# A change to a kernel

A Trainium2 kernel in raw Bass. Each change is traced through the code before it is run; then its result is given, and at the end why.

## The inputs

The reference program's inputs, by name, type and shape:

~~~text
L0_attn_x: float32 [4, 1024, 256]
L0_attn_Wq: float32 [256, 256]
L0_attn_Wk: float32 [256, 256]
L0_attn_Wv: float32 [256, 256]
L0_ffn_theta: float32 [256, 256]
L0_ffn_phi: float32 [256, 256]
L0_ffn_theta_noise: float32 [256, 256]
L0_ffn_phi_noise: float32 [256, 256]
L1_attn_w_qkv: float32 [3, 16, 16, 256]
L1_attn_w_o: float32 [256, 256]
L1_ffn_w1_w: float32 [1024, 256]
L1_ffn_w1_s: float32 [1024]
L1_ffn_w2_w: float32 [1024, 256]
L1_ffn_w2_s: float32 [1024]
L1_ffn_h1_w: float32 [1024, 1024]
L1_ffn_h1_s: float32 [1024]
L1_ffn_h2_w: float32 [1024, 1024]
L1_ffn_h2_s: float32 [1024]
L1_ffn_w3_w: float32 [256, 1024]
L1_ffn_w3_s: float32 [256]
~~~

## The kernel

This version passes the check below. Parts that the changes do not touch are left out, as marked.

~~~python
from contextlib import ExitStack
import concourse.bass as bass
import numpy as np
from concourse import mybir
B, S, D = 4, 1024, 256
HID = 1024
H, DK = 16, 16
P = 128
BANK = 512
KC = D // P
HC = HID // P
ST = S // P
HALF = 4
# ... lines 14 to 37 left out
NS = len(STEPS)
NSTEPS1 = B * ST
LEAD = NS + 5
# ... lines 41 to 52 left out
HEADS = [(pair, side) for pair in range(2) for side in range(2)]
# ... lines 54 to 59 left out
class Waits:
    def __init__(self, e):
        self.e, self.met = e, {}
    def wait_ge(self, sem, value):
        if value > self.met.get(sem.name, 0):
            self.met[sem.name] = value
            self.e.wait_ge(sem, value)
class Ring:
    def __init__(self, banks):
        self.banks, self.turn, self.holder, self.bank, self.before = list(banks), 0, {}, {}, {}
    def take(self, unit):
        b = self.banks[self.turn % len(self.banks)]
        self.turn += 1
        self.bank[unit], self.before[unit], self.holder[b] = b, self.holder.get(b), unit
GROUPS = {kind: group for group, kinds in (
    ("moments", "stats1 ostats1 stats3 ostats3 stats3t stats4 ostats4"),
    ("moments2", "stats2 ostats2"),
    ("applied", "apply1 oapply1 apply3 oapply3 apply3t apply4 oapply4"),
    ("added", "add3 add4"), ("tr", "tr2 tr3 tr4"), ("tr lo", "trlo2 trlo3 trlo4"), ("split", "trsplit3 qksplit3 otrsplit3"), ("qk", "qk1 qk3"),
    ("val", "val1 val3")) for kind in kinds.split()}
PIECES = [(name, c, n) for name, chunks, n in (("w1", KC, 1), ("w2", KC, 1), ("h1", HC, 1), ("h2", HC, 1), ("w3", HC, HC // 2))
# ... lines 81 to 112 stand in the diff
        return ([("val1", b, t) for t in range(0, ST, 2)] + [("qk1", b, half, c) for half in range(2) for c in range(KC)])
    vals = project(0)[:ST // 2]
    out += vals[:1] + [("fold1", 0), ("fold1", 1)] + vals[1:] + project(0)[ST // 2:] + [("apply1", 1, 0)]
    trig = [u for n in range(2) for u in (("trigload", n), *[("trig", n, k) for k in range(3)])] + [("sines",), ("centre",), ("waves",)]
    rnd = list(range(len(PIECES)))
    loads = list(range(len(PIECES)))
    for b in range(B):
        side = [[] for _ in range(ST)]
        if b + 1 < B:
            n = b + 1
            p = project(n)
            side = [[("tr1", n, 0, 0), ("tr1", n, 0, 1), ("stats1", n, 1), p[4]], [p[5], ("apply1", n, 1)],
                    [("tr1", n, 1, 0), ("tr1", n, 1, 1)], [p[0]], [p[6]], [p[1], p[7]], [p[2]], [p[3]]]
        if b + 2 < B:
            side[ST - 2].append(("stats1", b + 2, 0))
# ... lines 128 to 160 stand in the diff
    return out
def settle2(n):
    return [("root2", n), ("ostats2", n), ("oinv2", n), ("oapply2", n), ("add2", n)]
def order_third():
    def pre(b, half):
        return [("load3", b, half), ("begin stats3", b, half), ("stats3", b, half), ("apply3", b, half, 0),
                ("apply3", b, half, 1), ("tr3", b, half, 0), ("tr3", b, half, 1)]
    def proj(b, half):
        return [("qk3", b, half, m, c) for m in range(2) for c in range(KC)] + [("val3", b, half, t) for t in (0, 2)]
    follow = {"tr3": "trsplit3", "qk3": "qksplit3", "unturn3": "attn3", "otr3": "otrsplit3", "putmax3": "sendmax3"}
    out, late = [("begin3",)], []
    plan = {}
    def at(steps, units):
        for step, unit in zip(steps, units, strict=True):
            plan.setdefault(step, []).append(unit)
    total = STEPS3
    at([-LEAD + k for k in (0, 1, 3, 4, 5)], settle2(2 * B - 1))
    at([-LEAD + 5], [("ones3", 3)])
    for g in range(B * G):
        s0 = g * NS
        if g > 1:
            at([max(s0 - (36 if g % G else 25), -LEAD)], [("stack3", g, None)])
# ... lines 183 to 199 left out
    for s in range(-LEAD, total + 18):
        step = []
        steps.append(step)
        products, units, ahead = [], [], divmod(s + LEAD, NS) if s + LEAD < total else None
# ... lines 204 to 214 left out
        finish, late = late, []
# ... lines 216 to 226 left out
def order_third_and_fourth():
# ... lines 228 to 245 left out
    side = ahead(1)
    for layer in range(2):
        for half in range(2):
            for c in range(HC):
                if rest:
                    units = rest.pop(0)
# ... lines 252 to 256 left out
            out += side.pop(0)
    out += [u for oc in range(GRP) for u in (("silu4", 1, oc), ("gate4", 1, oc))]
    for n in range(1, 2 * B):
        more = n + 1 < 2 * B
        if more:
            out.append(("xload4", n + 1))
# ... lines 263 to 266 left out
        side = ahead(n + 1) if more else [[], [], [], []]
        side = [side[0], side[1] + outs[:1], side[2] + outs[1:], []]
        for layer in range(2):
            for half in range(2):
                out.append(("dense4", n, layer, half))
                out += side.pop(0)
# ... lines 273 to 276 left out
def sandwich(nc, x_in, wq0, wk0, wv0, theta, phi, theta_n, phi_n, wqkvT, woT, w1T, w2T, h1T, h2T,
             w3T, s1, s2, sh1, sh2, s3, out):
    ctx = ExitStack()
    with ctx:
        orders = {"first": order_first(), "fourth": order_third_and_fourth()}
        count, at, of_kind = {}, {}, {}
        for name in orders:
            for unit in orders[name]:
                group = GROUPS.get(unit[0], unit[0])
# ... lines 286 to 292 stand in the diff
        ring, ring4, pairs3 = Ring(range(4, 8)), Ring(range(4)), Ring((0, 2))
        for unit in orders["first"]:
            if unit[0] in hands_back and unit[0] != "exps1":
                ring.take(unit)
        pairs3.holder = {0: ("exps1", B - 1, ST - 2), 2: ("exps1", B - 1, ST - 1)}
        seventh = ring.holder[7]
        for unit in orders["fourth"]:
            if unit[0] == "begin3":
                ring.banks, ring.turn = [4, 5, 6], 0
            elif unit[0] == "max3":
                pairs3.take(unit)
            elif unit[0] == "scales4":
                ring4.holder = {bank: pairs3.holder[bank // 2 * 2] for bank in range(4)}
            elif unit[0] == "end3":
                ring4.holder.update({**{bank: ring.holder[bank] for bank in (4, 5, 6)}, 7: ("keep3", B * G - 1, 1)})
                ring4.banks = list(range(8))
            elif unit[0] == "dense4" and unit[1] or unit[0] == "part4" and unit[4] == 0:
                for k in range(GRP):
                    ring4.take(("dense4", *unit[1:4], k))
            elif unit[0] in ("tr4", "tsilu4", "silu4", "gate4", "last4", "ends4"):
                ring4.take(unit)
            elif unit[0] in hands_back and unit[0] not in ("dense4", "keep3"):
                ring.take(unit)
        last_st3 = {s: max((("st3", s, *head) for head in HEADS), key=at.get) for s in range(B * G * NS)}
# ... lines 317 to 320 left out
        splits = [u for u in orders["fourth"] if u[0] in ("tr3", "qk3", "otr3") and (u[0] == "otr3" or u[1])]
# ... lines 322 to 333 left out
        def done(engine, *unit):
            return sem(f"{engine} {GROUPS.get(unit[0], unit[0])}"), at[unit]
        def nth(engine, kind, n):
            if n >= 0 and kind in GROUPS:
                return done(engine, *of_kind[kind][n])
            return sem(f"{engine} {GROUPS.get(kind, kind)}"), max(n + 1, 0)
        def mark(engine, kind):
            return sem(f"{engine} {GROUPS.get(kind, kind)}"), 1
        def back(ring, unit):
            return freed(ring.before[unit])
# ... lines 344 to 365 left out
        psum = ctx.enter_context(nc.psum_tensor("psum", [P, 8, BANK], f32))
# ... lines 367 to 369 left out
        one = sb(ctx, "one", [P, 1])
        minus_mean = sb(ctx, "minus_mean", [P, P])
        flag = sb(ctx, "flag", [1, 1], i32)
# ... lines 373 to 382 left out
        with ExitStack() as ph:
            x = sb(ph, "x", [P, NT, D])
            trig = [sb(ph, "trig_hi", [P, KC, 2 * D], f32r), sb(ph, "trig_lo", [P, KC, 2 * D], f32r)]
# ... lines 386 to 389 left out
            cnt = sb(ph, "cnt", [P, 1])
            y1 = sb(ph, "y1", [P, 2, HALF, D])
# ... lines 392 to 394 left out
            pT = [sb(ph, f"pT_{k}", [P, ST, P], f32r) for k in ("hi", "lo")]
            raw1 = sb(ph, "raw", [P, 4, PIECE])
            nb, den, rden = [sb(ph, name, [P, 2]) for name in ("nb0", "den0", "rden0")]
# ... lines 398 to 407 left out
        angles, noise, turns = [raw1[:, 0, :], raw1[:, 1, :]], raw1[:, 2, :], raw1[:, 3, :]
# ... lines 409 to 499 left out
        def weight_loads(e, w, f):
            def load(name):
                e.dma_start(f.W[name][:, :, :], rows(weights[name])).then_inc(sem(f"load {name}"), 16)
            def wfirst4():
                for g in range((B - 1) * G, B * G):
                    wait_stacked(w, g)
                w.wait_ge(*done("pe", "val3", B - 1, 1, 2))
# ... lines 507 to 515 left out
        def tensor(e):
            w = Waits(e)
            def mm3(o, terms, start=True, stop=True):
                ops = [p for (lh, ll), (rh, rl) in terms for p in ((lh, rh), (lh, rl), (ll, rh))]
                for n, (l, r) in enumerate(ops):
                    m = e.matmul(o, l, r, start=start and n == 0, stop=stop and n == len(ops) - 1)
                return m
# ... lines 523 to 525 left out
            def tr1(b, h, c):
                u = ("tr1", b, h, c)
                bank = ring.bank[u]
                w.wait_ge(*back(ring, u))
# ... lines 530 to 533 left out
                m.then_inc(*mark("pe", "tr1"))
            def fold1(c):
                u = ("fold1", c)
                w.wait_ge(*done("dve", "weights1"))
                w.wait_ge(*back(ring, u))
                mm3(psum[:, ring.bank[u], 0:D],
                    [((w0[0][0][:, k, c * P:(c + 1) * P], w0[0][1][:, k, c * P:(c + 1) * P]), (w0[1][0][:, k, :], w0[1][1][:, k, :]))
                     for k in range(KC)]).then_inc(*mark("pe", "fold1"))
            def qk1(b, h, c):
                u, X = ("qk1", b, h, c), xT1[b % 2]
                w.wait_ge(*done("dve", "fold1", 1))
                w.wait_ge(*back(ring, u))
                w.wait_ge(*done("dve", "tr1", b, h, 1))
                cols = slice(h * BANK, (h + 1) * BANK)
                mm3(psum[:, ring.bank[u], :],
                    [((wm[0][:, k, c * P:(c + 1) * P], wm[1][:, k, c * P:(c + 1) * P]),
                      (X[0][:, k, cols], X[1][:, k, cols])) for k in range(KC)]).then_inc(*mark("pe", "qk1"))
            def val1(b, t):
# ... lines 552 to 554 left out
                w.wait_ge(*back(ring, u))
                w.wait_ge(*done("dve", "tr1", b, 1, 1))
                for n in range(2):
                    tok = slice((t + n) * P, (t + n + 1) * P)
                    m = mm3(psum[:, bank, n * D:(n + 1) * D], [((X[0][:, k, tok], X[1][:, k, tok]),
                                                                (w0[2][0][:, k, :], w0[2][1][:, k, :])) for k in range(KC)])
                m.then_inc(*mark("pe", "val1"))
            def scores1(b, i):
                n, Q, K = b * ST + i, qT[b % 2], xT1[b % 2]
                pair = (2 * (n % 2), 2 * (n % 2) + 1)
                w.wait_ge(*nth("act", "exps1", n - 2))
                w.wait_ge(*done("dve", "val1", b, ST - 2))
                w.wait_ge(*done("dve", "qk1", b, 1, 1))
                tok, w_all = slice(i * P, (i + 1) * P), (i + 1) * P
                for c0 in range(0, w_all, BANK):
                    cols = slice(c0, min(c0 + BANK, w_all))
                    mm3(psum[:, pair[c0 // BANK], 0:cols.stop - c0],
# ... lines 572 to 574 left out
                e.matmul(psum[:, pair[i * P // BANK], d:d + P], ident16[:, :], tri16[:, :], start=False,
                         stop=True).then_inc(*mark("pe", "scores1"))
            def turn1(b, i, g):
                u = ("turn1", b, i, g)
                bank, k = ring.bank[u], (b * ST + i) % 2
                w.wait_ge(*done("act", "exps1", b, i))
                w.wait_ge(*back(ring, u))
                for j in range(min(4, i + 1 - 4 * g)):
                    m = turn(bank, j, prob[:, k, (4 * g + j) * P:(4 * g + j + 1) * P])
                m.then_inc(*mark("pe", "turn1"))
# ... lines 585 to 594 stand in the diff
                for n, ang in enumerate(angles):
                    w.wait_ge(*nth("act", "sines", n))
                    for c in range(KC):
                        m = e.matmul(psum[:, ring.bank[u], n * D:(n + 1) * D], minus_mean[:, :], ang[:, c * D:(c + 1) * D],
                                     start=c == 0, stop=c == KC - 1)
                m.then_inc(*mark("pe", "centre"))
            def tr2(n, c):
                u = ("tr2", n, c)
                bank = ring.bank[u]
                w.wait_ge(*back(ring, u))
                w.wait_ge(*done("dve", "add1", n // 2, n % 2))
                for t in range(HALF):
                    m = turn(bank, t, x[:, n * HALF + t, c * P:(c + 1) * P])
                m.then_inc(*mark("pe", "tr2"))
            def tile2(n, t):
                u = ("tile2", n, t)
                T, tok = xT2, slice(t * P, (t + 1) * P)
                w.wait_ge(*back(ring, u))
                w.wait_ge(*done("dve", "waves"))
# ... lines 614 to 623 stand in the diff
                w.wait_ge(*back(ring, u))
                w.wait_ge(*done("dve", "apply3", b, h, 1))
                for t in range(HALF):
                    m = turn(bank, t, shared[:, t, c * P:(c + 1) * P])
                m.then_inc(*mark("pe", "tr3"))
            def qk3(b, h, m, c):
                u = ("qk3", b, h, m, c)
                w.wait_ge(*done("dve", "weights3"))
                w.wait_ge(*back(ring, u))
                w.wait_ge(*split_done("tr3", b, h, 1))
                o = m * D + c * P
                mm3(psum[:, ring.bank[u], :], [((wa[0][:, k, o:o + P], wa[1][:, k, o:o + P]), (xT3[0][:, k, :], xT3[1][:, k, :]))
                                                for k in range(KC)]).then_inc(*mark("pe", "qk3"))
            def val3(b, h, t):
                u = ("val3", b, h, t)
                w.wait_ge(*back(ring, u))
                w.wait_ge(*split_done("tr3", b, h, 1))
                for n in range(2):
                    tok = slice((t + n) * P, (t + n + 1) * P)
                    m = mm3(psum[:, ring.bank[u], n * D:(n + 1) * D],
                            [((xT3[0][:, k, tok], xT3[1][:, k, tok]), (wa[0][:, k, 2 * D:], wa[1][:, k, 2 * D:])) for k in range(KC)])
                m.then_inc(*mark("pe", "val3"))
            def rows_of(side, n):
                return slice(64 * side, 64 * side + n)
            def score3(g, n, pair, side):
                u, (i, k0, width), r = ("max3", g, n, pair), MAXBLOCKS[n], rows_of(side, KM)
                wait_stacked(w, g)
                w.wait_ge(*back(pairs3, u))
                e.matmul(psum[:, pairs3.bank[u] + side, 0:width], Qs[g % NST][r, pair, i * P:(i + 1) * P],
                         Ks[g % NST][r, pair, k0:k0 + width], start=True, stop=True).then_inc(*mark("pe", "score3"))
            def putmax3(g):
                u = ("putmax3", g)
                w.wait_ge(*back(ring, u))
# ... lines 657 to 659 left out
            def st3(s, pair, side):
# ... lines 661 to 667 left out
                w.wait_ge(*back(ring, u))
                e.matmul(psum[:, ring.bank[u], 0:width], Ks[g % NST][r, pair, j * P:(j + 1) * P],
                         Qs[g % NST][r, pair, q0:q0 + width], start=True, stop=True).then_inc(*mark("pe", "st3"))
            def pv3(s):
# ... lines 672 to 675 left out
                if j == 0:
# ... lines 677 to 680 left out
                    w.wait_ge(*done("act", "val3", b, 1, 2))
                w.wait_ge(*(done("pool", "mask3", s) if j * P >= c * BANK else done("act", *last_st3[s])))
                for pair, side in HEADS:
                    head, ct = 8 * pair + 2 * gl + side, 2 * pair + side
                    m = e.matmul(psum[32 * ct:32 * ct + VB, 7, BANK - width:BANK], va[b % 2][:, j, head * VW:head * VW + VB],
                                 pr[:, 2 * (s % 3) + pair, side, 0:width], start=j == 0, stop=j == 4 * c + 3)
                m.then_inc(*mark("pe", "pv3"))
            def unturn3(g, c):
                u = ("unturn3", g, c)
                w.wait_ge(*back(ring, u))
# ... lines 691 to 694 left out
            def otr3(b, h, t):
                u = ("otr3", b, h, t)
                w.wait_ge(*back(ring, u))
# ... lines 698 to 700 left out
                        m = turn(ring.bank[u], 2 * c + n, attn[:, HALF * h + t + n, c * P:(c + 1) * P])
                m.then_inc(*mark("pe", "otr3"))
            def wo3(b, h, t):
                u = ("wo3", b, h, t)
                w.wait_ge(*back(ring, u))
                w.wait_ge(*done("pool", "otrsplit3", b, h, t))
                for n in range(2):
                    tok = slice(n * P, (n + 1) * P)
                    m = mm3(psum[:, ring.bank[u], n * D:(n + 1) * D], [((aT[0][:, k, tok], aT[1][:, k, tok]), (wo[0][:, k, :], wo[1][:, k, :]))
# ... lines 710 to 716 stand in the diff
                split = "dve trlo4" if f.fast else "act tr4"
                def ready4(*unit):
                    engine, _, kind = split.partition(" ")
                    return done(engine, kind, *unit)
                def tr4(n, c):
                    u = ("tr4", n, c)
                    w.wait_ge(*back(ring4, u))
                    w.wait_ge(*(done("dve", "apply4", n) if n else done("dve", "apply3t")))
                    for t in range(HALF):
                        m = turn(ring4.bank[u], t, shared[:, t, c * P:(c + 1) * P])
                    m.then_inc(*mark("pe", "tr4"))
                def gated(kind, name, n, oc):
                    u = (kind, n, oc)
                    w.wait_ge(sem(f"load {name}"), 16)
                    w.wait_ge(*back(ring4, u))
                    bank, cols, last = ring4.bank[u], slice(oc * P, (oc + 1) * P), (KC - 1, len(f.parts) - 1)
                    for c in range(KC):
                        w.wait_ge(*ready4(n, c))
                        for k, xT in enumerate(f.xT):
# ... lines 736 to 747 left out
                def part4(n, layer, half, c):
# ... lines 749 to 752 left out
                    for q, oc in enumerate(ocs):
                        u = ("dense4", n, layer, half, q)
                        if c == 0:
                            w.wait_ge(*back(ring4, u))
# ... lines 757 to 764 left out
                def last4(n, t):
# ... lines 766 to 768 left out
                    w.wait_ge(*back(ring4, u))
# ... lines 770 to 775 left out
                def ends4(t):
# ... lines 777 to 779 left out
                    for tt in range(HALF):
                        w.wait_ge(*back(ring4, ("ends4", tt)))
# ... lines 782 to 793 left out
        def scalar(e):
# ... lines 795 to 800 left out
            def tr1(b, h, c):
                w.wait_ge(*done("pe", "tr1", b, h, c))
                if b > 1:
                    w.wait_ge(*done("pe", "scores1", b - 2, ST - 1))
                e.activation(xT1[b % 2][0][:, c, h * BANK:(h + 1) * BANK], psum[:, ring.bank["tr1", b, h, c], :],
                             ACT.Copy).then_inc(*mark("act", "tr1"))
            def fold1(c):
                w.wait_ge(*done("pe", "fold1", c))
                e.activation(wm[0][:, c, :], psum[:, ring.bank["fold1", c], 0:D], ACT.Copy, scale=-SC0).then_inc(*mark("act", "fold1"))
            def qk1(b, h, c):
                w.wait_ge(*done("pe", "qk1", b, h, c))
                if b > 1:
                    w.wait_ge(*done("pe", "scores1", b - 2, ST - 1))
                e.activation(qT[b % 2][0][:, c, h * BANK:(h + 1) * BANK], psum[:, ring.bank["qk1", b, h, c], :],
                             ACT.Copy).then_inc(*mark("act", "qk1"))
            def val1(b, t):
                w.wait_ge(*done("pe", "val1", b, t))
                if b > 1:
                    w.wait_ge(*done("pe", "weigh1", b - 2, ST - 1))
                e.activation(v1[b % 2][0][:, t:t + 2, :], psum[:, ring.bank["val1", b, t], :].rearrange("p (t d) -> p t d", t=2),
                             ACT.Copy).then_inc(*mark("act", "val1"))
            def exps1(b, i):
                n = b * ST + i
                k, w_all = n % 2, (i + 1) * P
                w.wait_ge(*done("dve", "scores1", b, i))
                if n > 1:
                    pb, pi = divmod(n - 2, ST)
                    w.wait_ge(*done("pe", "turn1", pb, pi, pi // 4))
                    w.wait_ge(*done("dve", "rden1", pb, pi))
                e.activation(prob[:, k, 0:w_all], psum[:, 2 * k:2 * k + 2, :].rearrange("p a n -> p (a n)")[:, 0:w_all], ACT.Exp,
                             bias=nb[:, k:k + 1], scale=-1.0, accum_out=den[:, k:k + 1]).then_inc(*mark("act", "exps1"))
            def turn1(b, i, g):
                n, kk = b * ST + i, min(4, i + 1 - 4 * g)
                w.wait_ge(*done("pe", "turn1", b, i, g))
                w.wait_ge(*nth("pe", "weigh1", n - 1))
# ... lines 836 to 842 stand in the diff
                if b:
                    w.wait_ge(*done("dve", "add1", b - 1, half))
# ... lines 845 to 851 stand in the diff
                    e.activation(ang, ang, ACT.Sin).then_inc(*mark("act", "sines"))
            def waves():
                w.wait_ge(*done("dve", "centre"))
                for n, ang in enumerate(angles):
                    e.activation(trig[0][:, :, n * D:(n + 1) * D], ang.rearrange("p (c d) -> p c d", c=KC),
                                 ACT.Copy).then_inc(*mark("act", "waves"))
            def weighed(n):
                piece = pieces1[n % 2]
                w.wait_ge(sem(f"rload {n % 2}"), 16 * (n // 2 + 1))
                e.activation(piece, piece.bitcast(u16).rearrange("p (n k) -> p n k", k=2)[:, :, 0], ACT.Copy,
                             accum_out=changed[:, n:n + 1]).then_inc(*mark("act", "weighed"))
            def tr2(n, c):
                w.wait_ge(*done("pe", "tr2", n, c))
                w.wait_ge(*(done("pe", "tile2", n - 1, HALF - 1) if n else done("pe", "fold1", KC - 1)))
                e.activation(xT2[0][:, c, :], psum[:, ring.bank["tr2", n, c], :], ACT.Copy).then_inc(*mark("act", "tr2"))
            def tile2(n, t):
                w.wait_ge(*done("pe", "tile2", n, t))
                w.wait_ge(*nth("dve", "power2", n * HALF + t - 2))
                w.wait_ge(*done("pool", "stats2", n))
                e.activation(sq[:, t % 2, :], psum[:, ring.bank["tile2", n, t], :], ACT.Square,
                             scale=moments["in2"][3][:, t:t + 1]).then_inc(*mark("act", "tile2"))
# ... lines 873 to 881 left out
            def weights3():
                for name, hi, raw in (("wqkv", wa[0], raw_wa), ("wo", wo[0], raw_wo)):
                    w.wait_ge(sem(f"load {name}"), 16)
                    e.activation(hi[:, :, :], raw, ACT.Copy).then_inc(*mark("act", "weights3"))
            def tr3(b, h, c):
                bank = ring.bank["tr3", b, h, c]
                w.wait_ge(*done("pe", "tr3", b, h, c))
# ... lines 889 to 891 left out
                else:
                    dst = xT3[0][:, c, :]
                    if h:
                        w.wait_ge(*done("pe", "val3", 0, 0, 2))
                e.activation(dst, psum[:, bank, :], ACT.Copy).then_inc(*mark("act", "tr3"))
            def qk3(b, h, m, c):
                w.wait_ge(*done("pe", "qk3", b, h, m, c))
# ... lines 899 to 901 left out
                else:
                    w.wait_ge(*done("pe", "scores1", B - 1, ST - 1))
                    w.wait_ge(*done("act", "weighed", len(PIECES) - 1))
                    dst = nat[m][0][:, c, h * BANK:(h + 1) * BANK]
                e.activation(dst, psum[:, ring.bank["qk3", b, h, m, c], :], ACT.Copy).then_inc(*mark("act", "qk3"))
            def val3(b, h, t):
                bank = ring.bank["val3", b, h, t]
                w.wait_ge(*done("pe", "val3", b, h, t))
# ... lines 910 to 916 left out
                m.then_inc(*mark("act", "val3"))
            def heads(ap, width):
                return ap.rearrange("p (h w) -> p h w", w=width)
            def putmax3(g):
# ... lines 921 to 923 left out
                e.activation(mT[0][:, :], psum[0:4 * ST, ring.bank["putmax3", g], 0:P], ACT.Copy, scale=-1.0).then_inc(*mark("act", "putmax3"))
            def st3(s, pair, side):
# ... lines 926 to 928 left out
                w.wait_ge(*done("pe", "st3", s, pair, side))
                w.wait_ge(*nth("pe", "pv3", s - 3))
                e.activation(pr[:, 2 * (s % 3) + pair, side, 0:width], psum[:, ring.bank["st3", s, pair, side], 0:width], ACT.Exp,
                             scale=SC1).then_inc(*mark("act", "st3"))
            def otr3(b, h, t):
                dst, free = raw_of(("otr3", b, h, t))
                w.wait_ge(*done("pe", "otr3", b, h, t))
                w.wait_ge(*free)
                e.activation(dst, psum[:, ring.bank["otr3", b, h, t], :], ACT.Copy).then_inc(*mark("act", "otr3"))
            def wo3(b, h, t):
                w.wait_ge(*done("pe", "wo3", b, h, t))
                e.activation(y3[:, h, t:t + 2, :], psum[:, ring.bank["wo3", b, h, t], :].rearrange("p (t d) -> p t d", t=2),
# ... lines 941 to 947 stand in the diff
                turns_ = {"raw": 0}
                def hidden_free(i, n, layer):
                    if layer == 0:
                        return nth("pe", "last4", HALF * (n - 1) - 1) if n > 1 else (sem("start"), 0)
                    if layer == 1:
                        return nth("pe", "last4", HALF * n - 1) if n else (sem("start"), 0)
                    return nth("pe", "dense4", (2 * n + 1) * HC - 1)
                def tr4(n, c):
# ... lines 956 to 961 left out
                def tsilu4(n, oc):
                    w.wait_ge(*done("pe", "tsilu4", n, oc))
                    w.wait_ge(*mark("dve", "scales4"))
                    w.wait_ge(*nth("dve", "gate4", n * HC + oc - 2))
                    e.activation(f.sil[:, oc % 2, :], psum[:, ring4.bank["tsilu4", n, oc], :], ACT.Tanh,
                                 scale=f.sc["s1/2"][:, oc:oc + 1]).then_inc(*mark("act", "tsilu4"))
                def silu4(n, oc):
                    w.wait_ge(sem("load scales"), 16 * 5)
                    w.wait_ge(*done("pe", "silu4", n, oc))
                    w.wait_ge(*nth("dve", "gate4", n * HC + oc - 2))
                    e.activation(f.sil[:, oc % 2, :], psum[:, ring4.bank["silu4", n, oc], :], ACT.Silu,
                                 scale=f.sc["s1"][:, oc:oc + 1]).then_inc(*mark("act", "silu4"))
# ... lines 974 to 980 left out
                def dense4(n, layer, half):
                    i = (n + layer) % 2
                    for q in range(GRP):
# ... lines 984 to 987 left out
                        w.wait_ge(*nth("pe", "dense4", nr))
                        if f.fast:
# ... lines 990 to 992 left out
                            e.activation(f.raw[:, k, :], psum[:, bank, :], ACT.Gelu,
                                         scale=f.sc[("h1", "h2")[layer]][:, oc:oc + 1]).then_inc(*mark("act", "dense4"))
                            w.wait_ge(*nth("act", "dense4", nr))
                            w.wait_ge(*hidden_free(1 - i, n, layer + 1))
                            e.activation(f.hid[1 - i][0][:, oc, :], f.raw[:, k, :], ACT.Copy).then_inc(*mark("act", "dense4 hi"))
                        else:
                            w.wait_ge(*hidden_free(1 - i, n, layer + 1))
                            e.activation(f.hid[1 - i][0][:, oc, :], psum[:, bank, :], ACT.Gelu,
                                         scale=f.sc[("h1", "h2")[layer]][:, oc:oc + 1]).then_inc(*mark("act", "dense4"))
                def endapply4():
                    _, _, _, rstd, term = moments["out"]
                    w.wait_ge(*mark("dve", "endstats4"))
                    for t in (2, 3):
                        e.activation(f.y[:, t, :], f.y[:, t, :], ACT.Identity, bias=term[:, t:t + 1],
                                     scale=rstd[:, t:t + 1]).then_inc(*mark("act", "endapply4"))
# ... lines 1008 to 1011 left out
        for unit in orders["fourth"]:
# ... lines 1013 to 1016 left out
        def raw_free(turn):
            return nth("dve", *raw_turns[turn - 2]) if turn > 1 else (sem("start"), 0)
# ... lines 1019 to 1029 left out
        def vector(e):
# ... lines 1031 to 1043 left out
            def guess(way, kind):
                _, mv, var, rstd, term = moments[way]
                w.wait_ge(*own.last())
                e.tensor_scalar(var[:, :], mv[:, :, 1], EPS, None, ALU.add).then_inc(*own.up())
# ... lines 1048 to 1050 left out
                e.tensor_scalar(rstd[:, :].bitcast(i32), term[:, :].bitcast(i32), -1.0, RSQRT_GUESS, ALU.mult,
                                ALU.add).then_inc(*mark("dve", kind))
# ... lines 1053 to 1071 left out
            def apply1(b, h):
# ... lines 1073 to 1075 left out
                if not apart and b:
                    w.wait_ge(*done("pe", "tr1", *((b, 0) if h else (b - 1, 1) if b > 1 else (0, 0)), 1))
                normalise(way, x_tiles(b, h), lambda t: dst[:, t, :]).then_inc(*mark("dve", "apply1"))
            def weights1():
                for n in range(3):
                    w.wait_ge(sem(f"load w0{n}"), 16)
                    w.wait_ge(*nth("act", "weights1", n))
                    m = e.tensor_tensor(w0[n][1][:, :, :], raw_w0[n], plain(w0[n][0][:, :, :]), ALU.subtract)
                m.then_inc(*mark("dve", "weights1"))
            def tr1(b, h, c):
                w.wait_ge(*done("act", "tr1", b, h, c))
                cols = slice(h * BANK, (h + 1) * BANK)
                low("tr1", xT1[b % 2][1][:, c, cols], psum[:, ring.bank["tr1", b, h, c], :], xT1[b % 2][0][:, c, cols])
            def fold1(c):
                w.wait_ge(*done("act", "fold1", c))
                e.scalar_tensor_tensor(wm[1][:, c, :], psum[:, ring.bank["fold1", c], 0:D], -SC0, plain(wm[0][:, c, :]), ALU.mult,
                                       ALU.subtract).then_inc(*mark("dve", "fold1"))
            def qk1(b, h, c):
                w.wait_ge(*done("act", "qk1", b, h, c))
                cols, T = slice(h * BANK, (h + 1) * BANK), qT[b % 2]
                low("qk1", T[1][:, c, cols], psum[:, ring.bank["qk1", b, h, c], :], T[0][:, c, cols])
            def val1(b, t):
                w.wait_ge(*done("act", "val1", b, t))
                V = v1[b % 2]
                low("val1", V[1][:, t:t + 2, :], psum[:, ring.bank["val1", b, t], :].rearrange("p (t d) -> p t d", t=2),
                    V[0][:, t:t + 2, :])
            def scores1(b, i):
                n = b * ST + i
                k, w_all = n % 2, (i + 1) * P
                w.wait_ge(*done("pe", "scores1", b, i))
                w.wait_ge(*nth("act", "exps1", n - 2))
                e.tensor_reduce(nb[:, k:k + 1], psum[:, 2 * k:2 * k + 2, :].rearrange("p a n -> p (a n)")[:, 0:w_all], AX.X,
                                ALU.min).then_inc(*mark("dve", "scores1"))
            def rden1(b, i):
# ... lines 1110 to 1116 stand in the diff
                w.wait_ge(*done("act", "turn1", b, i, g))
# ... lines 1118 to 1124 stand in the diff
            def oapply1(b, h):
                w.wait_ge(*done("pool", "ostats1", b, h))
                normalise("out", lambda t: y1[:, h, t, :], lambda t: y1[:, h, t, :]).then_inc(*mark("dve", "oapply1"))
            def trig_part(n, k):
                ang = angles[n]
                quarter, shift = (0.25, float(np.pi / 2)) if n == 0 else (0.0, 0.0)
                w.wait_ge(sem("load trig"), 32 * (n + 1))
                if k == 0:
                    e.tensor_tensor(ang, ang, noise, ALU.add).then_inc(*own.up())
                    w.wait_ge(*own.last())
                    e.tensor_scalar(turns, ang, 1 / TWO_PI, quarter, ALU.mult, ALU.add).then_inc(*own.up())
                    w.wait_ge(*own.last())
                    m = e.tensor_scalar(turns, turns, ROUND, None, ALU.add)
                elif k == 1:
                    w.wait_ge(*done("dve", "trig", n, 0))
                    e.tensor_scalar(turns, turns, -ROUND, None, ALU.add).then_inc(*own.up())
                    w.wait_ge(*own.last())
                    e.scalar_tensor_tensor(ang, turns, -C1, ang, ALU.mult, ALU.add).then_inc(*own.up())
                    w.wait_ge(*own.last())
                    m = e.scalar_tensor_tensor(ang, turns, -C2, ang, ALU.mult, ALU.add)
                else:
                    w.wait_ge(*done("dve", "trig", n, 1))
                    e.scalar_tensor_tensor(ang, turns, -C3, ang, ALU.mult, ALU.add).then_inc(*own.up())
                    w.wait_ge(*own.last())
                    e.tensor_scalar(ang, ang, shift, PI_BELOW, ALU.add, ALU.min).then_inc(*own.up())
                    w.wait_ge(*own.last())
                    m = e.tensor_scalar(ang, ang, -PI_BELOW, None, ALU.max)
                m.then_inc(*mark("dve", "trig"))
            def centre():
                w.wait_ge(*done("pe", "centre"))
# ... lines 1155 to 1158 left out
                m.then_inc(*mark("dve", "centre"))
            def waves():
                for n, ang in enumerate(angles):
                    w.wait_ge(*nth("act", "waves", n))
                    m = e.tensor_tensor(trig[1][:, :, n * D:(n + 1) * D], ang.rearrange("p (c d) -> p c d", c=KC),
                                        plain(trig[0][:, :, n * D:(n + 1) * D]), ALU.subtract)
                m.then_inc(*mark("dve", "waves"))
            def add1(b, h):
                w.wait_ge(*done("dve", "oapply1", b, h))
                rows_ = x[:, b * ST + HALF * h:b * ST + HALF * (h + 1), :]
                e.tensor_tensor(rows_, rows_, y1[:, h, :, :], ALU.add).then_inc(*mark("dve", "add1"))
            def stats2(n):
                w.wait_ge(*done("dve", "add1", n // 2, n % 2))
                if n:
                    w.wait_ge(*done("act", "tile2", n - 1, HALF - 1))
                moments_of("in2", x_tiles(n // 2, n % 2)).then_inc(*own.up())
                guess("in2", "stats2")
            def trlo2(n, c):
                w.wait_ge(*done("act", "tr2", n, c))
                low("trlo2", xT2[1][:, c, :], psum[:, ring.bank["tr2", n, c], :], xT2[0][:, c, :])
            def power2(n, t):
                w.wait_ge(*done("act", "tile2", n, t))
                if n > 1:
                    w.wait_ge(*done("dve", "add2", n - 2))
                e.tensor_tensor(pw[:, n % 2, t, :], sq[:, t % 2, 0:D], sq[:, t % 2, D:2 * D], ALU.add).then_inc(*mark("dve", "power2"))
# ... lines 1184 to 1189 left out
            def oinv2(n):
                _, mv, _, rstd, term = moments["out2"]
                w.wait_ge(*done("pool", "ostats2", n))
                e.scalar_tensor_tensor(term[:, :], mv[:, :, 0], -1.0, rstd[:, :], ALU.mult, ALU.mult).then_inc(*mark("dve", "oinv2"))
            def add2(n):
                w.wait_ge(*done("act", "oapply2", n))
                rows_ = x[:, n * HALF:(n + 1) * HALF, :]
                e.tensor_tensor(rows_, rows_, pw[:, n % 2, :, :], ALU.add).then_inc(*mark("dve", "add2"))
            def verdict():
# ... lines 1199 to 1206 stand in the diff
                    e.tensor_tensor(parts[1][:, :, :], raw, plain(parts[0][:, :, :]), ALU.subtract).then_inc(*own.up())
                w.wait_ge(*own.last())
                e.nop().then_inc(*mark("dve", "weights3"))
            def later3():
                w.wait_ge(*done("pe", "weigh1", B - 1, ST - 1))
                e.memset(later[:, 0:BANK - P], 0.0).then_inc(*own.up())
                e.tensor_scalar(later[:, BANK - P:], tri16[:, :], -1.0, None, ALU.mult).then_inc(*own.up())
                w.wait_ge(*own.last())
                e.nop().then_inc(*mark("dve", "later3"))
            def input3(b, h):
                return (lambda t: shared[:, t, :]) if b else x_tiles(b, h)
            def begin_stats3(b, h):
# ... lines 1219 to 1222 left out
                w.wait_ge(*(done("dve", "apply3", *((b, 0) if h else (b - 1, 1)), 1) if (b, h) != (0, 0) else done("dve", "apply1", B - 1, 1)))
                moments_of("in", input3(b, h), range(2))
            def stats3(b, h):
                moments_of("in", input3(b, h), range(2, 4)).then_inc(*own.up())
                guess("in", "stats3")
            def apply3(b, h, part):
                w.wait_ge(*done("pool", "stats3", b, h))
                if b == 0:
                    w.wait_ge(*(done("pe", "tr3", 0, 0, KC - 1) if h else done("pe", "tr1", B - 1, 1, 1)))
                normalise("in", input3(b, h), lambda t: shared[:, t, :], range(2 * part, 2 * part + 2)).then_inc(*mark("dve", "apply3"))
            def trlo3(b, h, c):
                w.wait_ge(*done("act", "tr3", b, h, c))
                low("trlo3", xT3[1][:, c, :], psum[:, ring.bank["tr3", b, h, c], :], xT3[0][:, c, :])
            def qklo3(b, h, m, c):
                w.wait_ge(*done("act", "qk3", b, h, m, c))
                cols = slice(h * BANK, (h + 1) * BANK)
                low("qklo3", nat[m][1][:, c, cols], psum[:, ring.bank["qk3", b, h, m, c], :], nat[m][0][:, c, cols])
            def max3(g, n, pair):
                bank, (i, k0, width) = pairs3.bank["max3", g, n, pair], MAXBLOCKS[n]
                w.wait_ge(*nth("pe", "putmax3", g - 2))
# ... lines 1243 to 1245 left out
                else:
                    w.wait_ge(*done("dve", "later3"))
                    w.wait_ge(*nth("dve", "max3", at["max3", g, n, pair] - 3))
                    for side in range(2):
                        w.wait_ge(*done("pe", "score3", g, n, pair, side))
# ... lines 1251 to 1263 left out
            def keep3(g, c):
                w.wait_ge(*done("pe", "pv3", g * NS + (3 if c == 0 else NS - 1)))
                w.wait_ge(*nth("pe", "unturn3", at["keep3", g, c] - 2))
                e.tensor_copy(oT[:, :], psum[:, 7, :]).then_inc(*mark("dve", "keep3"))
            def attn3(g, c):
# ... lines 1269 to 1274 left out
                if b:
                    w.wait_ge(*nth("pool", "add3", 2 * (b - 1) + c))
                else:
                    w.wait_ge(*done("dve", "weights3"))
# ... lines 1279 to 1422 left out
        def gpsimd(e):
# ... lines 1424 to 1447 left out
            def add(kind, dst, y, *ready):
# ... lines 1449 to 1451 left out
            def ones3(k):
# ... lines 1453 to 1462 left out
            def stats3(b, h):
# ... lines 1464 to 1499 left out
            def stack3(g, half):
# ... lines 1501 to 1520 left out
        def sync(e):
# ... lines 1522 to 1535 left out
            def rload(n):
# ... lines 1537 to 1557 left out
            def stack3(g, half):
# ... lines 1559 to 1617 left out
def kernel(**inputs):
# ... lines 1619 to 1634 left out
    for name, v in laid.items():
        v = np.ascontiguousarray(v)
        arrays[f"in_{name}"] = v
        args.append(nc.dram_tensor(f"in_{name}", v.shape, mybir.dt.from_np(v.dtype), kind="ExternalInput").ap())
    args.append(nc.dram_tensor("out_x", (B, S, D), f32, kind="ExternalOutput").ap())
# ... lines 1640 to 1642 left out
~~~

## The check

Each version is built for the chip and then run in the instruction-level simulator with its race detector on. The run must end, and the outputs must be finite and agree with the reference within bounds. A version can fail by a data race, a semaphore race, a deadlock, NaN or inf, wrong values, a read of memory that it has not written, or a refusal by the build. The simulator fills memory that was never written with NaN and refuses most reads of bytes that still belong to an earlier tile.

## Change 1, to the kernel above

~~~diff
--- before.py
+++ after.py
@@ -81,32 +81,42 @@
           for c in range(0, chunks, n)]
 def order_first():
     out = []
-    middle, late = {}, {}
+    middle, late, slot = {}, {}, {}
     def after(s, *units):
         late.setdefault(s, []).extend(units)
     def beside(s, *units):
         middle.setdefault(s, []).extend(units)
+    def alone(s, *units):
+        slot.setdefault(s, []).extend(units)
     def turned(kind, lo, *key):
         return [u for c in range(KC) for u in ((kind, *key, c), (lo, *key, c))]
     def products(n, *ts):
         return [u for t in ts for u in (("tile2", n, t), ("power2", n, t))]
     for n in range(2 * B - 1):
         s, (b, h) = 7 + HALF * n, divmod(n, 2)
-        beside(s - 2, ("ostats1", b, h))
-        after(s - 1, ("oapply1", b, h), ("add1", b, h), ("stats2", n))
-        beside(s, *turned("tr2", "trlo2", n))
+        after(s - 2, ("ostats1", b, h))
+        after(s - 1, ("oapply1", b, h), ("add1", b, h))
+        beside(s, *turned("tr2", "trlo2", n), ("stats2", n))
         if s + 2 < NSTEPS1:
             beside(s + 1, *products(n, 0, 1))
             beside(s + 2, *products(n, 2, 3))
-            for k, unit in enumerate(settle2(n)):
-                after(s + 3 + k, unit)
-    after(20, ("begin stats3", 0, 0), ("stats3", 0, 0))
-    after(22, ("apply3", 0, 0, 0), ("apply3", 0, 0, 1))
+            root, ostats, oinv, oapply, add = settle2(n)
+            alone(s + 4, root)
+            after(s + 5, ostats)
+            after(s + 6, oinv)
+            alone(s + 7, oapply)
+            after(s + 7, add)
+    after(19, ("begin stats3", 0, 0), ("stats3", 0, 0))
+    after(21, ("apply3", 0, 0, 0), ("apply3", 0, 0, 1))
     after(24, ("load weights3",))
     beside(25, *turned("tr3", "trlo3", 0, 0))
-    after(25, ("begin stats3", 0, 1), ("stats3", 0, 1), ("ones3", 0))
-    after(27, ("apply3", 0, 1, 0), ("apply3", 0, 1, 1), ("weights3",))
-    after(29, ("verdict",), ("flag",))
+    after(25, ("ones3", 0))
+    after(26, ("begin stats3", 0, 1), ("stats3", 0, 1))
+    after(27, ("weights3",))
+    after(28, ("apply3", 0, 1, 0), ("apply3", 0, 1, 1))
+    after(29, ("verdict",))
+    after(30, ("tally",))
+    middle[31].insert(0, ("flag",))
     out += [("stats1", 0, 0), ("stats1", 0, 1), ("weights1",), ("xload", 2), ("apply1", 0, 0), ("apply1", 0, 1),
             ("tr1", 0, 0, 0), ("tr1", 0, 0, 1), ("stats1", 1, 0), ("tr1", 0, 1, 0), ("tr1", 0, 1, 1)]
     def project(b):
@@ -128,33 +138,33 @@
             side[ST - 1].append(("apply1", b + 2, 0))
         for i in range(ST):
             n = b * ST + i
-            out.append(("scores1", b, i))
-            if n:
-                pb, pi = divmod(n - 1, ST)
-                out.append(("rden1", pb, pi))
-                out += [("turn1", pb, pi, g) for g in range(pi // 4 + 1)]
-            out.append(("exps1", b, i))
-            out += side[i] + middle.get(n, [])
+            pb, pi = divmod(n - 1, ST)
+            turns = [("rden1", pb, pi)] * (n > 0) + [("turn1", pb, pi, g) for g in range(pi // 4 + 1) if n]
+            turns += [("y1", *divmod(n - 2, ST))] * (n > 1)
+            own = slot.get(n, [])
+            if not own and not trig:
+                for k in rnd[:2]:
+                    own += [("weighed", k)] + [("rload", k) for k in loads[:1]]
+                    loads = loads[1:]
+                rnd = rnd[2:]
+            out += [("scores1", b, i)] + turns + [("exps1", b, i)]
+            out += side[i] + middle.get(n, []) + late.get(n, []) + own
             if n:
                 out.append(("weigh1", pb, pi))
-            out += late.get(n, [])
             if trig:
                 out += trig[:2]
                 trig = trig[2:]
                 if not trig:
                     out += [("rload", loads.pop(0)), ("rload", loads.pop(0))]
-            elif rnd:
-                out.append(("weighed", rnd.pop(0)))
-                if loads:
-                    out.append(("rload", loads.pop(0)))
     def project3(half, *ms):
         return [u for m in ms for c in range(KC) for u in (("qk3", 0, half, m, c), ("qklo3", 0, half, m, c))]
     def values3(half):
         return [("val3", 0, half, t) for t in (0, 2)]
     n, last = 2 * B - 1, settle2(2 * B - 2)
-    out += [("rden1", B - 1, ST - 1), ("turn1", B - 1, ST - 1, 0), ("turn1", B - 1, ST - 1, 1)] + products(n - 1, 0, 1) + late[NSTEPS1] + project3(0, 0)
-    out += [("weigh1", B - 1, ST - 1), ("ones3", 1)] + late[NSTEPS1 + 1] + project3(0, 1) + [("ostats1", B - 1, 1), ("stack3", 0, 0)]
-    out += late[NSTEPS1 + 2] + values3(0)
+    out += [("rden1", B - 1, ST - 1), ("turn1", B - 1, ST - 1, 0), ("turn1", B - 1, ST - 1, 1), ("y1", B - 1, ST - 2)]
+    out += products(n - 1, 0, 1) + late[NSTEPS1] + project3(0, 0)
+    out += [("weigh1", B - 1, ST - 1), ("y1", B - 1, ST - 1), ("ones3", 1)] + late[NSTEPS1 + 1] + project3(0, 1) + [("ostats1", B - 1, 1), ("stack3", 0, 0)]
+    out += slot[NSTEPS1 + 2] + late[NSTEPS1 + 2] + values3(0)
     out += turned("tr3", "trlo3", 0, 1) + products(n - 1, 2, 3) + [("oapply1", B - 1, 1), ("add1", B - 1, 1), ("stats2", n)]
     out += project3(1, 0) + [last[0]] + project3(1, 1) + [("stack3", 0, 1)] + values3(1) + turned("tr2", "trlo2", n)
     out += [("later3",), last[1], ("ones3", 2), ("stack3", 1, None)] + products(n, 0, 1) + last[2:3] + products(n, 2, 3) + last[3:]
@@ -286,7 +296,7 @@
                 count[group] = count.get(group, 0) + 1
                 at[unit] = count[group]
                 of_kind.setdefault(unit[0], []).append(unit)
-        hands_back = {"tr1": "dve", "fold1": "dve", "qk1": "dve", "val1": "dve", "centre": "dve", "turn1": "dve", "weigh1": "act", "exps1": "act", "verdict": "dve flag",
+        hands_back = {"tr1": "dve", "fold1": "dve", "qk1": "dve", "val1": "dve", "centre": "dve", "turn1": "dve", "weigh1": "act y1", "exps1": "act", "tally": "dve flag",
                       "tr2": "dve trlo2", "tile2": "act", "tr3": "act", "qk3": "act", "val3": "act",
                       "st3": "act", "putmax3": "dve sendmax3", "unturn3": "dve attn3", "otr3": "act", "wo3": "act",
                       "max3": "dve", "keep3": "dve", "tr4": "all", "tsilu4": "dve", "silu4": "act", "gate4": "dve", "dense4": "act", "last4": "dve"}
@@ -585,10 +595,12 @@
             def weigh1(b, i):
                 u = ("weigh1", b, i)
                 V = v1[b % 2]
-                w.wait_ge(*done("dve", "turn1", b, i, i // 4))
                 w.wait_ge(*back(ring, u))
-                mm3(psum[:, ring.bank[u], 0:D], [((pT[0][:, j, :], pT[1][:, j, :]), (V[0][:, j, :], V[1][:, j, :]))
-                                                  for j in range(i + 1)]).then_inc(*mark("pe", "weigh1"))
+                for g in range(i // 4 + 1):
+                    w.wait_ge(*done("dve", "turn1", b, i, g))
+                    m = mm3(psum[:, ring.bank[u], 0:D], [((pT[0][:, j, :], pT[1][:, j, :]), (V[0][:, j, :], V[1][:, j, :]))
+                                                          for j in range(4 * g, min(4 * g + 4, i + 1))], start=g == 0, stop=g == i // 4)
+                m.then_inc(*mark("pe", "weigh1"))
             def centre():
                 u = ("centre",)
                 w.wait_ge(*back(ring, u))
@@ -614,10 +626,10 @@
                 w.wait_ge(*done("dve", "trlo2", n, 1))
                 mm3(psum[:, ring.bank[u], :], [((T[0][:, c, tok], T[1][:, c, tok]), (trig[0][:, c, :], trig[1][:, c, :]))
                                                 for c in range(KC)]).then_inc(*mark("pe", "tile2"))
-            def verdict():
+            def tally():
                 w.wait_ge(*done("dve", "verdict"))
-                w.wait_ge(*back(ring, ("verdict",)))
-                e.matmul(psum[0:1, ring.bank["verdict",], 0:1], cnt[:, :], one[:, :], start=True, stop=True).then_inc(*mark("pe", "verdict"))
+                w.wait_ge(*back(ring, ("tally",)))
+                e.matmul(psum[0:1, ring.bank["tally",], 0:1], cnt[:, :], one[:, :], start=True, stop=True).then_inc(*mark("pe", "tally"))
             def tr3(b, h, c):
                 u = ("tr3", b, h, c)
                 bank = ring.bank[u]
@@ -710,7 +722,7 @@
                                                             for k in range(KC)])
                 m.then_inc(*mark("pe", "wo3"))
             perform("first", {"tr1": tr1, "fold1": fold1, "qk1": qk1, "val1": val1, "scores1": scores1, "turn1": turn1, "weigh1": weigh1,
-                              "centre": centre, "tr2": tr2, "tile2": tile2, "tr3": tr3, "qk3": qk3, "val3": val3, "verdict": verdict})
+                              "centre": centre, "tr2": tr2, "tile2": tile2, "tr3": tr3, "qk3": qk3, "val3": val3, "tally": tally})
             thirds = {"tr3": tr3, "qk3": qk3, "val3": val3, "score3": score3, "putmax3": putmax3, "st3": st3,
                       "pv3": pv3, "unturn3": unturn3, "otr3": otr3, "wo3": wo3}
             def fourth(f):
@@ -836,7 +848,7 @@
                 e.activation(pT[0][:, 4 * g:4 * g + kk, :],
                              psum[:, ring.bank["turn1", b, i, g], 0:kk * P].rearrange("p (k q) -> p k q", q=P),
                              ACT.Copy).then_inc(*mark("act", "turn1"))
-            def weigh1(b, i):
+            def y1_(b, i):
                 half, t, k = i // HALF, i % HALF, (b * ST + i) % 2
                 w.wait_ge(*done("pe", "weigh1", b, i))
                 w.wait_ge(*done("dve", "rden1", b, i))
@@ -845,7 +857,7 @@
                 else:
                     w.wait_ge(*done("dve", "weights1"))
                 e.activation(y1[:, half, t, :], psum[:, ring.bank["weigh1", b, i], 0:D], ACT.Copy,
-                             scale=rden[:, k:k + 1]).then_inc(*mark("act", "weigh1"))
+                             scale=rden[:, k:k + 1]).then_inc(*mark("act", "y1"))
             def sines():
                 w.wait_ge(*done("dve", "trig", 1, 2))
                 for ang in angles:
@@ -941,7 +953,7 @@
                              ACT.Copy).then_inc(*mark("act", "wo3"))
             seconds = {"tr2": tr2, "tile2": tile2, "root2": root2, "oapply2": oapply2, "tr3": tr3}
             perform("first", {**seconds, "weights1": weights1, "tr1": tr1, "fold1": fold1, "qk1": qk1, "val1": val1, "exps1": exps1,
-                              "turn1": turn1, "weigh1": weigh1, "sines": sines, "waves": waves, "weighed": weighed, "weights3": weights3, "qk3": qk3, "val3": val3})
+                              "turn1": turn1, "y1": y1_, "sines": sines, "waves": waves, "weighed": weighed, "weights3": weights3, "qk3": qk3, "val3": val3})
             thirds = {**seconds, "qk3": qk3, "val3": val3,
                       "putmax3": putmax3, "st3": st3, "otr3": otr3, "wo3": wo3}
             def fourth(f):
@@ -1110,7 +1122,7 @@
                 n = b * ST + i
                 k = n % 2
                 w.wait_ge(*done("act", "exps1", b, i))
-                w.wait_ge(*nth("act", "weigh1", n - 2))
+                w.wait_ge(*nth("act", "y1", n - 2))
                 e.reciprocal(rden[:, k:k + 1], den[:, k:k + 1]).then_inc(*mark("dve", "rden1"))
             def turn1(b, i, g):
                 kk = min(4, i + 1 - 4 * g)
@@ -1118,7 +1130,7 @@
                 low("turn1", pT[1][:, 4 * g:4 * g + kk, :],
                     psum[:, ring.bank["turn1", b, i, g], 0:kk * P].rearrange("p (k q) -> p k q", q=P), pT[0][:, 4 * g:4 * g + kk, :])
             def ostats1(b, h):
-                w.wait_ge(*done("act", "weigh1", b, HALF * h + HALF - 1))
+                w.wait_ge(*done("act", "y1", b, HALF * h + HALF - 1))
                 w.wait_ge(*(done("dve", "oapply1", *((b, 0) if h else (b - 1, 1))) if (b, h) != (0, 0) else done("dve", "apply1", 0, 1)))
                 moments_of("out", lambda t: y1[:, h, t, :]).then_inc(*own.up())
                 guess("out", "ostats1")
@@ -1199,8 +1211,8 @@
                 w.wait_ge(*done("act", "weighed", len(PIECES) - 1))
                 e.tensor_reduce(cnt[:, :], changed[:, :], AX.X, ALU.add).then_inc(*mark("dve", "verdict"))
             def flag_():
-                w.wait_ge(*done("pe", "verdict"))
-                e.tensor_scalar(flag[:, :], psum[0:1, ring.bank["verdict",], 0:1], 0.0, None, ALU.is_gt).then_inc(*mark("dve", "flag"))
+                w.wait_ge(*done("pe", "tally"))
+                e.tensor_scalar(flag[:, :], psum[0:1, ring.bank["tally",], 0:1], 0.0, None, ALU.is_gt).then_inc(*mark("dve", "flag"))
             def weights3():
                 for n, (parts, raw) in enumerate(((wa, raw_wa), (wo, raw_wo))):
                     w.wait_ge(*nth("act", "weights3", n))
~~~

### Trace

1. Hunks in order.
   - `order_first`, top: new `slot` dict with `alone`. `ostats1` moves to `after(s - 2)`, `stats2` to `beside(s)`, the `settle2` units to s+4 through s+7, the third-block units by a step or two. `verdict` splits from the new unit `tally`.
   - `order_first`, loop and tail: new `("y1", b, i)` units, two `weighed` per free step, `late` now ahead of `weigh1`.
   - `hands_back`: `weigh1` freed by `act y1`; `tally` by `dve flag`.
   - PE `weigh1`: per-group waits and a split accumulation. PE `verdict` renamed `tally`.
   - ACT `weigh1` becomes `y1_`, semaphore `act y1`. DVE `rden1`, `ostats1` and `flag_` wait on the new names. The perform maps follow.

2. Are all y1 units emitted, each after its product? In the loop, `[("y1", *divmod(n - 2, ST))] * (n > 1)` gives units 0 to 29 at steps 2 to 31. The tail adds (3,6) and (3,7). `weigh1(pb, pi)` for unit n-1 closes step n, so unit 0 is multiplied at step 1 and read at step 2; unit 29 at steps 30 and 31; unit 30 is multiplied at step 31 and read in the tail. Unit 31 has both in the tail, `weigh1` first. At n=0, pb=-1, but `* (n > 0)` and `if n` drop those units. All 32 have an `at` entry in order.

3. Can the ring (banks 4 to 7) block on a `weigh1` bank now held into the next step? `y1` follows the next step's turn1 units.
   - Step 4: `weigh1(0,3)`, then trig units 8 and 9, `sines` and `centre`, which takes a bank. Step 5 takes `turn1(0,4,0)` and `turn1(0,4,1)`, then y1(0,3). That is three takes; the fourth, reusing the bank, comes after y1.
   - Step 31: after `weigh1` of unit 29, two turn1 takes, then y1(29).
   - Tail: `weigh1` of unit 30, two turn1 takes, `y1` of (3,6), then tile2.
   A reuse waits on an earlier unit each time. `"act y1"` has the same engine-and-kind form as `"dve trlo2"`.

4. Does `tally` hold its bank too long? It sits in late[30], ahead of `weigh1` at step 30. Next takes: that weigh1, turn1(3,6,0) and turn1(3,6,1) at step 31: three. `middle[31].insert(0, ("flag",))` puts flag before tr2(6), the fourth take. middle[31] exists, since n=6 gives s=31. `flag_` waits on `done("pe", "tally")`, and tally on verdict from late[29]. This closes.

5. Is `weighed` complete before verdict? PIECES come to 2+2+8+8+2=22. The 11 trig units drain two a step, ending at step 5, which also emits rload 0 and 1. Slots are occupied at 11, 15, 19, 23, 27, 31 and 14, 18, 22, 26, 30. The first eleven free steps are 6 to 10, 12, 13, 16, 17, 20, 21: eleven, times two, 22. The last is at step 21, before 29. The order is weighed 0, rload 2, weighed 1, rload 3, so each `pieces1[n % 2]` is refilled after its reader in order; the body of `rload` is left out. `own += ` extends only an empty default list or one created in that step, never a stored slot list.

6. Does `add2` precede the `oapply2` it needs? `alone(s + 7, oapply)` and `after(s + 7, add)` meet at `late.get(n, []) + own`, so add2 comes first in the listing. Late[14] is add2(0), oapply1(1,0), add1(1,0); slot[14] is oapply2(0). DVE stops at `done("act", "oapply2", n)`. Could ACT depend on DVE work behind it? The late lists at 14, 18, 22, 26 and 30 put only DVE and Pool work and the PE tally between the two; ACT reaches oapply2 from exps1 and side units whose DVE producers are earlier. Its operand chain, root2 at s+4, ostats2 at s+5 and oinv2 at s+6, also precedes add2. tally waits on verdict, ahead of add2(4). The inversion therefore costs a stall, not a cycle. In the tail, `slot[NSTEPS1 + 2] + late[NSTEPS1 + 2]` has them straight, and key 34 exists from s=27.

7. Is the split accumulation right? For i=7, g=0 waits turn1(b,7,0) and multiplies j=0..3 with start=True, stop=False; g=1 waits its own turn and covers j=4..7 with start=False, stop=True. For i=3 a single group has both. `mm3` starts only at `n == 0` of the first call. The Trainium skill says that first_mm clears the bank's bits, and that flags of 0 accumulate where set. No other matmul enters the bank between, and `back(ring, u)` comes before both. The semaphore is on the last matmul, and the skill states that MATMULs complete in program order. ACT turn1 still waits for `nth("pe", "weigh1", n - 1)` before pT is overwritten; the low half follows through `done("act", "turn1", ...)`.

8. Buffers around y1. `rden1` of n waits for `nth("act", "y1", n - 2)`, emitted at step n, while rden1 of n is at step n+1: ordered and earlier. `y1_` waits for its own rden1. Overwriting y1 at b>0 waits for `add1(b-1, half)`: listed at step 8b+4·half-2, against the first y1 at 8b+4·half+2. `ostats1` of a half is in late[s-2]=4n+5, the step in which y1 of unit 4n+3 is emitted, ahead of late. Its wait on `done("act", "y1", b, HALF * h + HALF - 1)` is satisfiable.

9. Other moved units.
   - `stats2(n)` at s waits for add1(n) at s-1 and tile2(n-1,3) at s-2; ACT tile2 at s+1 waits for the Pool part. ostats2(n) at s+5 follows stats2(n+1) at s+4, the same order as before, so the `moments2` counts stay monotone.
   - power2(n) needs add2(n-2), at s-1.
   - stats3(0,0) at 19 needs apply1(3,1), at step 17. apply3(0,0) at 21 needs tr1(3,1,1), at 18. stats3(0,1) at 26 follows apply3(0,0,1) at 21; apply3(0,1) at 28 follows tr3 at 25. add2(0) at 14 and add2(1) at 18 precede the reads of x; lines 1219 to 1222 are left out.

10. Stale names. Every printed wait on `act weigh1` or `pe verdict` has moved to `act y1` or `pe tally`; `done("dve", "verdict")` still has its producer. Two semaphore names appear and two disappear, and no buffer is added.

11. Weighing. The riskiest new access is `y1_` reading a weigh1 bank one step late; `done("pe", "weigh1", b, i)` and the reuse wait on `act y1` close it. The add2 and oapply2 inversion is the riskiest order, and step 6 finds no cycle. No printed line gives a fault, so the forecast is a pass, with a little doubt for the left-out waits.

Verdict before the run: it passes the check (chance of passing: 86 in 100).

### Result

The version passed the check. It also gave the right result on a Trainium2 chip.

## Why change 1 passed

A near version deadlocked:

~~~text
DeadlockException: Deadlock detected!
simulate(): machine quiescent with 33 timeline(s) still parked — deadlock:
  core 0 I-1671: parked on SemWait { wait: SyncWait { sync_type: semaphore, id: 129, ant_name: Some("dve_flag"), wait_mode: sem_ge_imm, wait_value: Some(1), wait_reg: None }, receive_overhead_ns: 12 }
  core 0 I-17150: parked on SemWait { wait: SyncWait { sync_type: semaphore, id: 122, ant_name: Some("pe_tr"), wait_mode: sem_ge_imm, wait_value: Some(15), wait_reg: None }, receive_overhead_ns: 8 }
[cut]
~~~

From that version to this one:

~~~diff
--- before.py
+++ after.py
@@ -117,5 +117,5 @@
     after(29, ("verdict",))
     after(30, ("tally",))
-    after(31, ("flag",))
+    middle[31].insert(0, ("flag",))
     out += [("stats1", 0, 0), ("stats1", 0, 1), ("weights1",), ("xload", 2), ("apply1", 0, 0), ("apply1", 0, 1),
             ("tr1", 0, 0, 0), ("tr1", 0, 0, 1), ("stats1", 1, 0), ("tr1", 0, 1, 0), ("tr1", 0, 1, 1)]
~~~

The easiest place to break is the life of `tally`'s PSUM bank, now spread over two steps. `tally` is in late[30], ahead of the `weigh1` that closes step 30. It takes one of the four banks of `Ring(range(4, 8))`; that `weigh1` and the two turn1 units of step 31 take the next three, and `tr2(6,0)` takes `tally`'s bank again. Through `"tally": "dve flag"`, PE's `w.wait_ge(*back(ring, u))` then needs `flag_` to have run. `middle[31].insert(0, ("flag",))` lists flag before `tr2(6,0)` and `trlo2(6,0)`, so DVE reaches it in time.

The near version listed flag by `after(31, ("flag",))`, behind all of middle[31]. PE waited for `dve_flag` >= 1. ACT's tr2 waited for `pe_tr` >= 15: twelve tr2 units of n=0 to 5, two tr3 units of step 25, then `tr2(6,0)` as the fifteenth. DVE would be at `trlo2(6,0)`, waiting for ACT, with flag queued behind it. I-1671 is likely PE's tr2 and I-17150 ACT's; DVE's own entry is cut.

The deciding rule comes from the code: a unit that frees a bank must precede, on its engine's in-order list, any unit that depends on the bank's next taker. The body of `freed` is not printed; the message's `dve_flag` agrees with this reading.

The trace in hindsight. Step 4 decided it: it counted three takes between `tally` and `tr2(6)` and named the insert into middle[31] as the line that puts flag first, which is exactly the line the near version lacks. Step 11 nevertheless ranked the y1 read and the add2/oapply2 inversion as the riskiest, above this one. The pass settles for the simulator step 6's doubt that add2 listed ahead of oapply2 might close a cycle, and the semaphore naming in step 3. Steps 3, 4 and 7 lean on the left-out body of `freed`, step 6 on those of root2 and oapply2, step 5 on `rload`, and step 9 on the lines it names as left out.

To carry over. When a unit that takes a ring bank and the unit that frees it are moved to different steps, count the takes between them, and check that the freeing unit precedes, on its own engine's list, every unit that depends on the bank's next taker.
